# A change to a kernel

A Trainium2 kernel in raw Bass. Each change is traced through the code before it is run; then its result is given, and at the end why.

## The inputs

From the reference program:

~~~python
kernel_name = 'mk_decoder_postln_d2_seqx_r8_83b1b7'
~~~

The reference program's inputs, by name, type and shape:

~~~text
x: float32 [8, 128, 512]
ctx_4096: float32 [8, 128, 512]
L0_attn_Wq: float32 [512, 512]
L0_attn_bq: float32 [512]
L0_attn_Wk: float32 [512, 512]
L0_attn_bk: float32 [512]
L0_attn_Wv: float32 [512, 512]
L0_attn_bv: float32 [512]
L0_attn_Wo: float32 [512, 512]
L0_attn_bo: float32 [512]
L0_ffn_base_W: float32 [512, 512]
L0_ffn_gate_W: float32 [28, 512]
L0_ffn_lora_A: float32 [28, 8, 512]
L0_ffn_lora_B: float32 [28, 512, 8]
L1_attn_Wqkv: float32 [1536, 512]
L1_attn_q_ln_w: float32 [512]
L1_attn_q_ln_b: float32 [512]
L1_attn_k_ln_w: float32 [512]
L1_attn_k_ln_b: float32 [512]
L1_attn_Wout: float32 [512, 512]
L1_xattn_Wq: float32 [1536, 512]
L1_xattn_Wk: float32 [384, 512]
L1_xattn_Wv: float32 [384, 512]
L1_xattn_Wo: float32 [512, 1536]
L1_ffn_A: float32 [8, 16, 512]
L1_ffn_B: float32 [8, 512, 16]
L1_ffn_Wr: float32 [8, 512]
L1_ffn_br: float32 [8]
~~~

## The kernel

This version passes the check below. Parts that the changes do not touch are left out, as marked.

~~~python
from contextlib import ExitStack
import numpy as np
import concourse.bass as bass
from concourse import mybir
F32 = mybir.dt.float32
F32R = mybir.dt.float32r
BF16 = mybir.dt.bfloat16
ALU = mybir.AluOpType
ACT = mybir.ActivationFunctionType
AX = mybir.AxisListType.X
P = 128
B, L, D = 8, 128, 512
KT = D // P
SLOTS = 2
TRIPS = B // SLOTS
LAYERS = 6
# ... lines 17 to 25 left out
XH, XKV, XD = 16, 4, 96
XG = XH // XKV
# ... lines 28 to 32 left out
LH, LR = 8, 16
EPS = 1e-5
# ... lines 35 to 39 left out
def shape_constants():
# ... lines 41 to 56 left out
    hold = lambda m: np.concatenate([m[: L - 1], m[L - 1:].sum(0, keepdims=True)], 0)
# ... lines 58 to 70 left out
    scale, shift = np.zeros((P, 4)), np.zeros((P, 4))
    for which in range(2):
# ... lines 73 to 87 left out
def nth(trip, per_trip, j, before=0):
# ... lines 89 to 96 stand in the diff
        def sb(name, shape, dt=F32):
            at = place[0]
            place[0] += -(-(2 if dt == BF16 else 4) * int(np.prod(shape[1:])) // 32) * 32
            assert place[0] <= ARENA_END, (name, place[0])
            return nc.alloc_sbuf_tensor_at(name, shape, dt, offset=at)
        def sem(name):
            return es.enter_context(nc.semaphore(name))
        def per_slot(name):
            return [sem(f"{name}{s}") for s in range(SLOTS)]
        both = range(SLOTS)
# ... lines 107 to 109 left out
        NL = LH * LR + LH
        WORDS = 32832
        wr = sb("wr", [P, WORDS], F32R)
        def region(at, k, n, parts=P):
# ... lines 114 to 124 left out
        NXG = XG * XD
# ... lines 126 to 136 left out
        w_xq = [region(AT_XQ + g * 2 * KT * NXG, KT, NXG) for g in range(XKV)]
# ... lines 138 to 143 stand in the diff
        table = early("table", [P, 12 * P], SPARE + 32 * P)
        (DX, DC, DCS, DO, DOS, DL, I1, I2, E1, E2, O1, O2) = [table[:, i * P:(i + 1) * P] for i in range(12)]
        br_row = sb("br_row", [P, LH])
        ident = sb("ident", [P, P])
        ident16, causal16 = sb("ident16", [P, P], BF16), sb("causal16", [P, 2, PAD], BF16)
        small = sb("small_sb", [P, 8])
        row_scale, row_shift = small[:, 0:4], small[:, 4:8]
# ... lines 151 to 156 stand in the diff
        st = [sb(f"stats{s}", [P, 176]) for s in both]
        lag2 = [early(f"lag2_{s}", [P, KT, 8], SPARE + 44 * P + 32 * s) for s in both]
        gate2 = [early(f"gate2_{s}", [P, 8], SPARE + 44 * P + 64 + 8 * s) for s in both]
# ... lines 160 to 163 left out
        hTh = sb("hTh", [P, KT, SLOTS, 2, P], F32R)
        hTl = sb("hTl", [P, KT, SLOTS, 2, P], F32R)
        xk_split = sb("xk_split", [XD, SLOTS, 2, XT], F32R)
        bank = [[es.enter_context(nc.psum_tensor(f"bank{s}_{i}", [P, 512], F32)) for i in range(4)] for s in both]
# ... lines 168 to 171 left out
        def xb(trip, s):
            return x_all[:, trip * SLOTS + s, :]
        def view(s, at, n, parts=P):
            return tank[s][0:parts, at:at + n]
# ... lines 176 to 197 left out
        pr = [[view(1 - b % 2, 2048 + 512 * i, 512) for i in range(2)] for b in range(B)]
        pr[1] = sums_of[0][0:2]
# ... lines 200 to 206 stand in the diff
        xpT = [view(s, 2816, XG * XT) for s in both]
# ... lines 208 to 219 stand in the diff
            return xq_banks(trip, g)[0][:, :].rearrange("p (j s t) -> p j s t", j=2, s=SLOTS)
        def third_head(trip, g):
            return xq_banks(trip, g)[1][:, 0:XT].rearrange("p (s t) -> p s t", s=SLOTS)
# ... lines 223 to 231 left out
        w_split = sem("w_split")
        w_hi = sem("w_hi")
        w_hi_rest = sem("w_hi_rest")
# ... lines 235 to 241 stand in the diff
        xT_psum = per_slot("xT_psum")
        xT_hi = per_slot("xT_hi")
        xT_ready = per_slot("xT_ready")
        branch_psum = per_slot("branch_psum")
        ln_var = per_slot("ln_var")
        ln_rstd = per_slot("ln_rstd")
        x_ready = per_slot("x_ready")
# ... lines 249 to 294 left out
        mixture_ready = sem("mixture_ready")
# ... lines 296 to 298 left out
        mixed_ready = per_slot("mixed_ready")
# ... lines 300 to 305 stand in the diff
        xv_psum = per_slot("xv_psum")
# ... lines 307 to 309 left out
        xq_hi = sem("xq_hi")
        xq_ready = sem("xq_ready")
        xk_hi = per_slot("xk_hi")
        xks_ready = per_slot("xks_ready")
        xs_psum = per_slot("xs_psum")
# ... lines 315 to 325 left out
        FREE = len(raw)
# ... lines 327 to 332 left out
        BN, MV, RSTD, SHIFT = slice(0, 6), slice(6, 8), slice(8, 9), slice(9, 10)
        QKBN, QKMV, QKRSTD = slice(12, 24), slice(24, 28), slice(28, 30)
        NEGMAX, ROWMAX, ROWSUM = slice(32, 64), slice(64, 96), slice(96, 128)
        LAGNEG, LAGSUM = slice(128, 132), slice(132, 136)
        TOP2 = slice(136, 144)
        ONE_A, ONE_B, ONE_C = slice(144, 145), slice(145, 146), slice(146, 147)
# ... lines 339 to 352 stand in the diff
            first = c * CH // HT * HT + c % (HT // CH)
# ... lines 354 to 369 left out
        def batch(l, b, per=1, j=1):
            return (l * B + b) * per + j
        def step(l, i, per=1):
# ... lines 373 to 389 left out
        def halved(p):
# ... lines 391 to 396 stand in the diff
            return ap.bitcast(F32)
# ... lines 398 to 411 left out
        def all_tiles(name, at, k, n, parts=P):
# ... lines 413 to 428 left out
                    + [(a["w_al"].rearrange("p k n -> p (k n)"), KT * NL, P, AT_AL, KT * NL)] + all_tiles("w_bl", AT_BL, 1, D))
        PIECES_XQ = [PIECES_XV + KT + j * (KT + NXG // P) for j in range(XKV - 1)]
        PIECES_XO = [PIECES_XQ[g] + KT for g in range(XKV - 1)] + [PIECES_XQ[2] + KT + NXG // P]
        PIECES_FF = PIECES_XO[3] + NXG // P + 2
# ... lines 433 to 439 left out
        def _(sp):
# ... lines 441 to 444 left out
            def fetch(pieces, trip, per_trip, before, which):
                for p, (src, n, parts, _, _) in list(enumerate(pieces))[which]:
                    sp.wait_ge(w_split, nth(trip, per_trip, FREE + p - 1, before))
                    sp.dma_start(raw[p % 2][0:parts, 0:n], src).then_inc(raw_loaded[p % 2], 16)
            def load_context(src, b, s):
                sp.dma_start(cin[s][:, :], row(src, b)).then_inc(c_loaded[s], 16)
# ... lines 451 to 457 stand in the diff
            sp.dma_start(raw_w0(0), a["w0_q"]).then_inc(ld_w0[0], 16)
            for i, n in enumerate(("bq", "bk")):
                sp.dma_start(by_column[i], a[n].partition_broadcast(P)).then_inc(ld_c, 16)
# ... lines 461 to 525 left out
            sp.wait_ge(shift_ready, 2 * B)
            for i, n in enumerate(("qw", "qb", "kw", "kb")):
                sp.dma_start(by_column[i], a[n].partition_broadcast(P)).then_inc(ld_rows, 16)
# ... lines 529 to 541 stand in the diff
        def _(pe):
            mm = nc.tensor.matmul
            def mm3(dst, lhs, rhs, start, stop):
                mm(dst, lhs[1], rhs[0], start=start, stop=False)
                mm(dst, lhs[0], rhs[1], start=False, stop=False)
                return mm(dst, lhs[0], rhs[0], start=False, stop=stop)
            def pair(w, *at):
                return w[0][at], w[1][at]
# ... lines 550 to 563 stand in the diff
                    return
# ... lines 565 to 762 left out
            def mixture_period(k):
# ... lines 764 to 772 left out
# ... lines 773 to 779 stand in the diff
                    shifted_sum(k - 1)
            def gates_and_rank(trip, s):
                pe.wait_ge(xT_ready[s], turned(trip, MOE))
# ... lines 783 to 814 left out
            def cross_kept_values(trip, s, n):
                t = 1 - n
                if n > 0:
# ... lines 818 to 824 stand in the diff
# ... lines 825 to 829 left out
            def cross_q(trip, g, tiles_of_q=range(XG - 1)):
                for j in tiles_of_q:
                    if j == 0:
# ... lines 833 to 838 stand in the diff
                        out_rows = xq_banks(trip, g)[j // 2][:, j % 2 * XT:(j % 2 + 1) * XT]
                        ins = mm3(out_rows, pair(w_xq[g], ALL, k, slice(j * P, (j + 1) * P)),
                                  (hTh[:, k, :, 1, :], hTl[:, k, :, 1, :]), k == 0, k == KT - 1)
                    if j > 0:
                        ins.then_inc(xq_psum, 1)
# ... lines 844 to 873 left out
            def cross_out(trip, s, g):
                pe.wait_ge(xo_ready[s], nth(trip, XKV, g + 1))
                pe.wait_ge(w_split, FREE + PIECES_XO[g] + XG * XD // P)
                n = XG * XD // P
                for m in range(n):
                    ins = mm3(bank[s][3][:, :], (hTh[:, m, s, 0, :], hTl[:, m, s, 0, :]), pair(w_xo, ALL, g * n + m),
                              g == 0 and m == 0, g == XKV - 1 and m == n - 1)
                if g == XKV - 1:
# ... lines 882 to 905 stand in the diff
# ... lines 906 to 937 left out
            pe.wait_ge(w_split, FREE + PIECES_MOE)
            each(gates_and_rank, 0)
            each(base, 0)
# ... lines 941 to 953 stand in the diff
            each(gates_and_rank, 2)
            for i in range(FIRST + 1, FIRST + 3):
# ... lines 956 to 962 stand in the diff
# ... lines 963 to 969 left out
# ... lines 970 to 976 stand in the diff
            ins.then_inc(xT_psum[1], 1)
# ... lines 978 to 989 left out
            pe.wait_ge(w_split, FREE + PIECES_XV + KT)
            for s in (1, 0):
                cross_kept_values(0, s, 0)
# ... lines 993 to 1038 stand in the diff
                copy(x_place(l, b)[0], tiles(m_bank[u % 2][:, :])).then_inc(x_rows_hi, 1)
# ... lines 1040 to 1043 left out
            def qk_split(l, i, b):
# ... lines 1045 to 1050 left out
                for e in range(2):
                    ins = av(qk[b % RING][:, 2 * i + e, :, :], tiles(m_bank[u % 2][:, :]), ACT.Identity,
                             bias=row_shift[:, 2 * i + e:2 * i + e + 1], scale=row_scale[:, 2 * i + e:2 * i + e + 1])
# ... lines 1054 to 1156 left out
            def gated_split(trip, s):
                act.wait_ge(mixedT_psum[s], mix(trip, MOE))
                copy(hTh[0:GH * ER, 0:2, s, 0, :], tiles(bank[s][2][0:GH * ER, 0:2 * P], 2)).then_inc(inner_hi[s], 1)
# ... lines 1160 to 1165 stand in the diff
                elif trip == 0:
                    act.wait_ge(v_ready, batch(1, B - 1))
                copy(hTh[:, :, s, 0, :], tiles(cin[s][:, :])).then_inc(inner_hi[s], 1)
# ... lines 1169 to 1177 left out
            def cross_kept_values(trip, s, n):
# ... lines 1179 to 1183 left out
                copy(xv[s][:, t * NKV:(t + 1) * NKV], bank_of_xv(trip, s, n)[:, 0:NKV]).then_inc(xv_ready[s], 1)
            def cross_q(trip, g):
                n = nth(trip, 2 * XKV, 2 * g)
# ... lines 1187 to 1192 stand in the diff
                act.wait_ge(xq_psum, n + 2)
                copy(fourth[2 * NARROW:XD], third_head(trip, g)[XD:P]).then_inc(xq_fourth, 1)
                copy(hi[:, 2, :, :], third_head(trip, g)[0:XD])
                act.wait_ge(xq_fourth, nth(trip, XKV, g + 1))
                copy(hi[:, 3, :, :], fourth).then_inc(xq_hi, 1)
# ... lines 1198 to 1202 left out
            def cross_probs(trip, s, g):
                if (trip, s, g) == (0, 1, 0):
                    act.wait_ge(xs_psum[s], 2)
                for i in range(2):
                    act.wait_ge(xmax_ready[s], nth(trip, 2 * XKV, 2 * g + i + 1))
                    for j in range(2):
                        h = 2 * i + j
                        ins = av(xp[s][:, h * XT:(h + 1) * XT], bank[s][i][:, j * XT:(j + 1) * XT], ACT.Exp,
                                 bias=st[s][:, NEGMAX.start + h:NEGMAX.start + h + 1], scale=XD ** -0.5,
# ... lines 1212 to 1217 left out
            def route_exp(trip, s):
                act.wait_ge(mixmax_ready[s], mix(trip, FF))
                av(st[s][:, EIGHT], st[s][:, EIGHT], ACT.Exp, bias=st[s][:, ONE_A], scale=1.0,
# ... lines 1221 to 1236 stand in the diff
            for i in range(FIRST, DRAIN + 1):
# ... lines 1238 to 1260 left out
                context_spectrum(3, i)
# ... lines 1262 to 1300 stand in the diff
            attention_step(1, DRAIN + 2)
# ... lines 1302 to 1308 left out
            o_split(1, B - 1)
# ... lines 1310 to 1338 stand in the diff
            for i in range(FREE):
                nc.gpsimd.memset(raw[i][:, 0:1], 0.0).then_inc(w_split, 1)
# ... lines 1341 to 1343 left out
            def steps_done(ins):
                pool_taken[0] += 1
                ins.then_inc(pool_step, 1)
                pool.wait_ge(pool_step, pool_taken[0])
            def hold():
                pool.nop(nofuse=True)
# ... lines 1350 to 1401 left out
            def rstd(y, trip, s):
                pool.wait_ge(ln_var[s], seq(trip, y))
                nc.gpsimd.tensor_tensor(st[s][:, RSTD], st[s][:, MV][:, 1:2], half[:, 0:1], ALU.pow
                                        ).then_inc(ln_rstd[s], 1)
                if y in NORMED_BY_ACT:
                    pool.wait_ge(ln_rstd[s], normed(trip, y, 1))
# ... lines 1408 to 1417 stand in the diff
                nc.gpsimd.tensor_tensor(lo, src, f32(hi), ALU.subtract).then_inc(w_split, 1)
            def split(pieces, p, trip, per_trip, before, alone):
# ... lines 1420 to 1425 left out
            def each(step, *args):
                for s in both:
                    step(*args, s) if step is rstd else step(args[0], s, *args[1:])
# ... lines 1429 to 1558 left out
            for p in range(2 * KT, 2 * KT + XG * XD // P):
                split(rest, p, 0, 0, PIECES_XV, PIECES_ALONE)
# ... lines 1561 to 1575 stand in the diff
# ... lines 1576 to 1578 left out
            def steps_done(y, trip, ins):
                taken[0] += 1
                ins.then_inc(dve_step, 1)
# ... lines 1582 to 1589 stand in the diff
# ... lines 1590 to 1674 left out
            def attention_step(l, i):
# ... lines 1676 to 1695 left out
                for n, kind in enumerate("qk"):
                    if of_step(i, kind) is not None:
# ... lines 1698 to 1706 stand in the diff
                var = st[s][:, MV][:, 1:2]
                v.tensor_scalar(var, var, EPS, None, ALU.add).then_inc(ln_var[s], 1)
# ... lines 1709 to 1744 left out
            def add_mixture(b):
# ... lines 1746 to 1753 left out
                var = st[s][:, LAGMV][:, 1:2]
# ... lines 1755 to 1770 left out
            def gated(trip, s):
# ... lines 1772 to 1775 left out
                steps_done(MOE, trip, v.reciprocal(st[s][:, ONE_C], st[s][:, ONE_B]))
                steps_done(MOE, trip, v.tensor_scalar(e, e, st[s][:, ONE_C], 16.0 / ER, ALU.mult, ALU.mult))
# ... lines 1778 to 1794 stand in the diff
            def cross_split(trip, s, g):
                dve.wait_ge(xk_hi[s], nth(trip, XKV, g + 1))
                v.tensor_tensor(xks[s][1], xkT[s][:, g * XT:(g + 1) * XT], f32(xks[s][0]), ALU.subtract).then_inc(xks_ready[s], 1)
# ... lines 1798 to 1817 left out
            def cross_heads(trip, s, g):
                dve.wait_ge(xo_hi[s], nth(trip, XKV, g + 1))
                n = XG * XD // P
                v.tensor_tensor(hTl[:, 0:n, s, 0, :], tiles(bank[s][0][:, 0:XG * XD], n), f32(hTh[:, 0:n, s, 0, :]), ALU.subtract
                                ).then_inc(xo_ready[s], 1)
# ... lines 1823 to 1829 stand in the diff
                dve.wait_ge(mixexp_ready[s], mix(trip, FF))
# ... lines 1831 to 1868 stand in the diff
# ... lines 1869 to 1882 left out
# ... lines 1883 to 1919 stand in the diff
            weighed(1, B - 2)
# ... lines 1921 to 1929 left out
# ... lines 1930 to 1955 stand in the diff
def kernel(**inputs):
# ... lines 1957 to 1960 left out
    turned = i["ctx_4096"].transpose(0, 2, 1).reshape(B, KT, P, L).transpose(0, 2, 1, 3).reshape(B, P, D)
# ... lines 1962 to 1992 left out
~~~

## The check

Each version is built for the chip and then run in the instruction-level simulator with its race detector on. The run must end, and the outputs must be finite and agree with the reference within bounds. A version can fail by a data race, a semaphore race, a deadlock, NaN or inf, wrong values, a read of memory that it has not written, or a refusal by the build. The simulator fills memory that was never written with NaN and refuses most reads of bytes that still belong to an earlier tile.

## Change 1, to the kernel above

~~~diff
--- before.py
+++ after.py
@@ -89,8 +89,7 @@
     return trip * per_trip + (j + before)
 def decoder(nc, a, out):
     A0, AC, MOE, A1, XA, FF = range(LAYERS)
-    NORMED_BY_ACT = (MOE, FF)
-    TURNED = {MOE: 0, XA: 1, FF: 2}
+    NORMED_BY_ACT = (MOE,)
     es = ExitStack()
     with es:
         place = [ARENA]
@@ -138,6 +137,7 @@
         w_xk = region(AT_XK, KT, NKV)
         w_xv, w_xo = region(AT_XV, KT, NKV), region(AT_XO, NXO, D)
         w_al, w_bl = region(AT_AL, KT, NL), region(AT_BL, 1, D)
+        at_raw = place[0]
         raw = [sb(f"raw{i}", [P, max(PIECE, KT * NL)]) for i in range(2)]
         def early(name, shape, at):
             return nc.alloc_sbuf_tensor_at(name, shape, F32, offset=ARENA + 4 * at)
@@ -151,6 +151,7 @@
         half = sb("half", [P, 2])
         scratch = sb("scratch", [P, H])
         x_all = sb("x_all", [P, B, D])
+        at_cin = place[0]
         cin = [sb(f"cin{s}", [P, D]) for s in both]
         at_tank = place[0]
         tank = [sb(f"tank{s}", [P, TANK]) for s in both]
@@ -200,7 +201,7 @@
         lagv = [view(1 - s, 3072, 512) for s in both]
         lage = [view(1 - s, 3584, 512) for s in both]
         hg = [view(0, 256 * s, NE * ER) for s in both]
-        low = [view(s, 0, P) for s in both]
+        low = [view(0, 3840 + s * P, P) for s in both]
         xkT = [view(s, 0, XKV * XT, XD) for s in both]
         xv = [view(s, 1024, 2 * NKV) for s in both]
         xp = [view(s, 1792, XG * XT) for s in both]
@@ -208,12 +209,14 @@
         xq_parts = [wr[0:XD, at:at + XG * XT].rearrange("p (j s t) -> p j s t", j=XG, s=SLOTS) for at in (AT_AL, AT_BL)]
         first_xq = [nc.alloc_sbuf_tensor_at(f"first_xq{i}", [XD, XG, SLOTS, P], F32R, offset=at_tank + 4 * (TANK + 1792 + i * XG * XT))
                     [:, :, :, :] for i in range(2)]
+        later_xq = [nc.alloc_sbuf_tensor_at(f"later_xq{i}", [XD, XG, SLOTS, P], F32R, offset=at)[:, :, :, :]
+                    for i, at in enumerate((at_raw, at_cin))]
         fourth = view(1, 3840, XT, XD).rearrange("p (s t) -> p s t", s=SLOTS)
         xks = [(xk_split[:, s, 0, :], xk_split[:, s, 1, :]) for s in both]
         places = ([(j * WIDE // P, j * WIDE % P, j, 0, WIDE) for j in range(4)]
                   + [(4 * WIDE // P, j * NARROW, j, WIDE, NARROW) for j in range(4)])
         def xq_of(trip, g):
-            return first_xq if (trip, g) == (0, 0) else xq_parts
+            return later_xq if trip > 0 else first_xq if g == 0 else xq_parts
         def xq_banks(trip, g):
             return bank[0][2], bank[0][0] if (trip, g) == (0, 0) else bank[1][2]
         def two_heads(trip, g):
@@ -235,7 +238,6 @@
         dve_step = sem("dve_step")
         x_loaded = per_slot("x_loaded")
         x_rest = sem("x_rest")
-        ld_small = sem("ld_small")
         c_loaded = per_slot("c_loaded")
         stored = per_slot("stored")
         x_biased = sem("x_biased")
@@ -300,6 +302,13 @@
         mixedT_psum = per_slot("mixedT_psum")
         mixedT_ready = per_slot("mixedT_ready")
         inner_hi = per_slot("inner_hi")
+        low_hi = sem("low_hi")
+        cross_added = sem("cross_added")
+        ff_psum = sem("ff_psum")
+        ff_added = sem("ff_added")
+        ff_var = sem("ff_var")
+        ff_rstd = sem("ff_rstd")
+        ff_ready = sem("ff_ready")
         cT_ready = per_slot("cT_ready")
         xk_psum = sem("xk_psum")
         xk_ready = sem("xk_ready")
@@ -339,14 +348,20 @@
         EIGHT = slice(148, 156)
         LAGBN, LAGMV, LAGRSTD, LAGSHIFT = slice(160, 166), slice(166, 168), slice(168, 169), slice(169, 170)
         def seq(trip, y, j=1):
-            return nth(trip, 1, j, {A0: 0, MOE: 1, A1: 2, XA: 3, FF: 4}[y] * TRIPS)
+            return nth(trip, 1, j, {A0: 0, MOE: 1, A1: 2, XA: 3}[y] * TRIPS)
         def branched(trip, y, j=1):
-            return nth(trip, 1, j, {MOE: 0, XA: 1, FF: 2}[y] * TRIPS)
-        def turned(trip, y, ahead=0):
-            return nth(trip, 1, 1 + ahead, TURNED[y] * TRIPS)
+            return nth(trip, 1, j, {MOE: 0, XA: 1}[y] * TRIPS)
+        def turned(trip, y):
+            if y == MOE:
+                return trip + 1
+            if y == XA:
+                return TRIPS + max(1, 2 * trip)
+            return TRIPS + 2 * trip + (3 if trip + 1 < TRIPS else 2)
+        def inner(trip, y):
+            return nth(trip, 1, 1, {MOE: 0, XA: 1}[y] * TRIPS)
         def normed(trip, y, j):
-            per_trip = [0 if z in (A0, AC, A1) else 2 if z in NORMED_BY_ACT else 1 for z in range(LAYERS)]
-            return nth(trip, per_trip[y], j, TRIPS * sum(per_trip[:y]))
+            per_trip = {MOE: 2, XA: 1}[y]
+            return nth(trip, per_trip, j, {MOE: 0, XA: 2}[y] * TRIPS)
         def one_of(trip):
             return nth(trip, 1, 1)
         def heads_of(c):
@@ -391,6 +406,8 @@
             return len([q for q in HALVED if q < p])
         def shared(i):
             return i // STEPS, i % STEPS % 2, i % STEPS // 2
+        def row_of(trip, s, per=1, j=1):
+            return nth(trip * SLOTS + s, per, j)
         def mix(trip, y):
             return nth(trip, 1, 1, TRIPS if y == FF else 0)
         def f32(ap):
@@ -451,7 +468,7 @@
             def context_used(trip, s):
                 sp.wait_ge(cT_ready[s], one_of(trip))
             def store(trip, s):
-                sp.wait_ge(x_ready[s], seq(trip, FF))
+                sp.wait_ge(ff_ready, row_of(trip, s))
                 sp.dma_start(row(out, trip * SLOTS + s), xb(trip, s)).then_inc(stored[s], 16)
             load_x(0)
             sp.dma_start(ident[:, :], a["masks"][:, 0:P]).then_inc(ld_masks, 16)
@@ -529,13 +546,19 @@
             fetch(pieces, 0, 0, PIECES_A0, slice(B + 4, None))
             self_attention(1)
             fetch(pieces_from_A1(), 0, 0, PIECES_XV, slice(2, None))
-            for t in range(TRIPS - 1):
-                for s in both:
-                    context_used(t, s)
-                    load_context(a["ctxT"], (t + 1) * SLOTS + s, s)
             for t in range(TRIPS):
                 for s in both:
-                    store(t, s)
+                    if t + 1 < TRIPS:
+                        context_used(t, s)
+                        if t > 0:
+                            for e in both:
+                                sp.wait_ge(xs_psum[e], nth(t, 2 * XKV, 2 * XKV))
+                        load_context(a["ctxT"], (t + 1) * SLOTS + s, s)
+                for s in both:
+                    if t > 0:
+                        store(t - 1, s)
+            for s in both:
+                store(TRIPS - 1, s)
             for s in both:
                 sp.wait_ge(stored[s], 16 * TRIPS)
         @block.tensor
@@ -550,14 +573,13 @@
             ALL = slice(None)
             def xT(s, k):
                 return hTh[:, k, s, 1, :], hTl[:, k, s, 1, :]
-            def x_to_features(trip, s, y, ahead, b):
-                t, of = (0, y + 1) if trip + ahead == TRIPS else (trip + ahead, y)
-                if of - 1 == AC:
-                    pe.wait_ge(mixture_ready, t * SLOTS + s + 1)
+            def x_to_features(trip, s, y, b):
+                if y == MOE:
+                    pe.wait_ge(mixture_ready, trip * SLOTS + s + 1)
                 else:
-                    pe.wait_ge(x_ready[s], seq(t, of - 1))
+                    pe.wait_ge(x_ready[s], seq(trip, {XA: A1, FF: XA}[y]))
                 for m in range(KT):
-                    ins = nc.tensor.transpose(bank[s][b][:, m * P:(m + 1) * P], xb(t, s)[:, m * P:(m + 1) * P], ident[:, :])
+                    ins = nc.tensor.transpose(bank[s][b][:, m * P:(m + 1) * P], xb(trip, s)[:, m * P:(m + 1) * P], ident[:, :])
                 ins.then_inc(xT_psum[s], 1)
             def bank_taken(u):
                 if u < 2:
@@ -773,7 +795,7 @@
                 if k == B - 1:
                     pe.wait_ge(ctxf_ready, 2 * B)
                     pe.wait_ge(lagf_ready, 2 * (B - 1))
-                    each(x_to_features, 0, MOE, 0, 2)
+                    each(x_to_features, 0, MOE, 2)
                 if 2 <= k < B - 1:
                     shifted_sum(k - 2)
                 if k >= B - 2:
@@ -818,7 +840,7 @@
                     pe.wait_ge(xv_ready[s], nth(trip, 2, 1))
                     pe.wait_ge(cT_ready[s], one_of(trip))
                 elif trip > 0:
-                    pe.wait_ge(ln_var[s], seq(trip, XA, 0))
+                    pe.wait_ge(cross_added, row_of(trip - 1, s))
                 if trip == 0 and n == 0:
                     pe.wait_ge(exp_ready, step(1, B * STEPS - 1, 2))
                 if trip == 0 and n > 0 and s > 0:
@@ -833,6 +855,8 @@
                         for s in both:
                             pe.wait_ge(xT_ready[s], turned(trip, XA))
                         pe.wait_ge(xq_ready, nth(trip, XKV, g))
+                        if trip > 1 and g == 0:
+                            pe.wait_ge(ff_added, row_of(trip - 2, 1))
                         if g > 0:
                             pe.wait_ge(w_split, FREE + PIECES_XQ[g - 1] + KT)
                     for k in range(KT):
@@ -882,24 +906,21 @@
                     ins.then_inc(branch_psum[s], 1)
             def routes_and_low(trip, s):
                 pe.wait_ge(xT_ready[s], turned(trip, FF))
+                if trip == 0:
+                    pe.wait_ge(w_split, FREE + PIECES_FF)
                 for k in range(KT):
-                    ins = mm3(bank[s][0][:, 0:NL], xT(s, k), pair(w_al, ALL, k), k == 0, k == KT - 1)
+                    ins = mm3(bank[s][2][:, 0:NL], xT(s, k), pair(w_al, ALL, k), k == 0, k == KT - 1)
                 ins.then_inc(mix_psum[s], 1)
             def low_to_rank(trip, s):
                 pe.wait_ge(mixed_ready[s], mix(trip, FF))
                 nc.tensor.transpose(bank[s][2][:, 0:P], low[s], ident[:, :]).then_inc(mixedT_psum[s], 1)
             def heads_out(trip, s):
                 pe.wait_ge(mixedT_ready[s], mix(trip, FF))
-                mm3(bank[s][3][:, :], (hTh[:, 0, s, 0, :], hTl[:, 0, s, 0, :]), pair(w_bl, ALL, 0), True, True).then_inc(branch_psum[s], 1)
+                mm3(bank[s][2][:, :], (hTh[:, KT - 1, s, 0, :], hTl[:, KT - 1, s, 0, :]), pair(w_bl, ALL, 0), True, True
+                    ).then_inc(ff_psum, 1)
             def each(step, trip, *args):
                 for s in both:
                     step(trip, s, *args)
-            def last_layer(trip, more):
-                each(routes_and_low, trip)
-                if more:
-                    each(x_to_features, trip, FF, 1, 1)
-                each(low_to_rank, trip)
-                each(heads_out, trip)
             pe.wait_ge(ld_masks, 16)
             for i in range(FIRST, DRAIN):
                 attention_step(0, i)
@@ -941,13 +962,13 @@
             lag_weights_to_lags(B - 1)
             lag_spectrum(B - 1)
             each(gated_to_rank, 0)
-            each(x_to_features, 0, MOE, 1, 0)
+            each(x_to_features, 1, MOE, 0)
             each(experts_out, 0)
             each(gates_and_rank, 1)
             each(base, 1)
             shifted_sum(B - 1)
             each(gated_to_rank, 1)
-            each(x_to_features, 1, MOE, 1, 0)
+            each(x_to_features, 2, MOE, 0)
             each(experts_out, 1)
             pe.wait_ge(w_split, FREE + PIECES_QKV1)
             attention_step(1, FIRST)
@@ -956,7 +977,7 @@
                 attention_step(1, i)
             each(base, 2)
             each(gated_to_rank, 2)
-            each(x_to_features, 2, MOE, 1, 0)
+            each(x_to_features, 3, MOE, 0)
             each(experts_out, 2)
             for i in range(FIRST + 3, FIRST + 5):
                 attention_step(1, i)
@@ -970,7 +991,7 @@
             maxima_turned(1, B - 1)
             scores(1, DRAIN)
             pe.wait_ge(max_ready, step(1, B * STEPS - 1, 2))
-            x_to_features(0, 0, XA, 0, 2)
+            x_to_features(0, 0, XA, 2)
             pe.wait_ge(x_ready[1], seq(0, A1))
             for m in range(KT):
                 ins = nc.tensor.transpose(bank[0][0][:, m * P:(m + 1) * P], xb(0, 1)[:, m * P:(m + 1) * P], ident[:, :])
@@ -993,46 +1014,56 @@
             cross_kept_values(0, 1, 1)
             attention_out(1, B - 1)
             for trip in range(TRIPS):
-                if trip > 0:
+                more, behind = trip + 1 < TRIPS, trip > 0
+                if behind:
                     cross_q(trip, 0)
                     each(cross_kept_values, trip, 0)
                 cross_keys(trip)
-                if trip > 0:
+                if behind:
                     cross_kept_values(trip, 1, 1)
                 cross_kept_values(trip, 0, 1)
                 for g in range(XKV):
                     each(cross_scores, trip, g)
                     if g + 1 < XKV:
                         cross_q(trip, g + 1)
-                    else:
-                        each(x_to_features, trip, XA, 1, 2)
+                    elif behind:
+                        each(routes_and_low, trip - 1)
                     if g > 0:
                         each(cross_out, trip, g - 1)
+                    if g + 2 == XKV and behind:
+                        pe.wait_ge(xq_ready, nth(trip, XKV, XKV))
+                        each(x_to_features, trip - 1, FF, 2)
                     each(cross_probsT, trip, g)
                     each(cross_values, trip, g)
-                each(cross_out, trip, XKV - 1)
-            pe.wait_ge(w_split, FREE + PIECES_FF)
-            for trip in range(TRIPS - 1):
-                last_layer(trip, True)
-            last_layer(TRIPS - 1, False)
+                if behind:
+                    each(low_to_rank, trip - 1)
+                if more:
+                    each(x_to_features, trip + 1, XA, 1)
+                cross_out(trip, 0, XKV - 1)
+                if behind:
+                    each(heads_out, trip - 1)
+                cross_out(trip, 1, XKV - 1)
+            each(x_to_features, TRIPS - 1, FF, 1)
+            pe.wait_ge(ff_added, row_of(TRIPS - 2, 1))
+            each(routes_and_low, TRIPS - 1)
+            each(low_to_rank, TRIPS - 1)
+            each(heads_out, TRIPS - 1)
         @block.scalar
         def _(act):
             av = nc.scalar.activation
             copy = nc.scalar.copy
-            def xT_split(trip, s, y, ahead, b):
-                act.wait_ge(xT_psum[s], turned(trip, y, ahead))
+            def xT_split(trip, s, y, b):
+                act.wait_ge(xT_psum[s], turned(trip, y))
                 copy(hTh[:, :, s, 1, :], tiles(bank[s][b][:, :])).then_inc(xT_hi[s], 1)
-            def norm_x(y, trip, s):
-                act.wait_ge(ln_rstd[s], normed(trip, y, 2))
+            def norm_x(trip, s):
+                act.wait_ge(ln_rstd[s], normed(trip, MOE, 2))
                 av(xb(trip, s), xb(trip, s), ACT.Identity, bias=st[s][:, SHIFT], scale=st[s][:, RSTD]).then_inc(x_ready[s], 1)
             def split_hi(pieces, p, trip, per_trip, done):
                 src, hi, _ = halves(pieces, p)
                 act.wait_ge(raw_loaded[p % 2], loaded_piece(p, trip, per_trip, done))
                 copy(hi, src).then_inc(w_hi, 1)
-            def close_layer(y, trip):
-                for s in both:
-                    if y in NORMED_BY_ACT:
-                        norm_x(y, trip, s)
+            def close_layer(trip):
+                each(norm_x, trip)
             def x_rows_split(l, b):
                 u = m_uses[l, "x", b]
                 act.wait_ge(m_full[u % 2], u // 2 + 1)
@@ -1160,6 +1191,8 @@
             def context_split(trip, s):
                 act.wait_ge(c_loaded[s], nth(trip, 16, 16, 16 * TRIPS))
                 act.wait_ge(branch_psum[s], branched(trip, XA, 0))
+                if trip > 1:
+                    act.wait_ge(ff_psum, row_of(trip - 2, s))
                 if trip == 0 and s == 0:
                     u = m_uses[1, "o", B - 1]
                     act.wait_ge(m_full[u % 2], u // 2 + 1)
@@ -1187,6 +1220,8 @@
                 hi = xq_of(trip, g)[0]
                 act.wait_ge(xq_psum, n + 1)
                 act.wait_ge(xq_ready, nth(trip, XKV, g))
+                if (trip, g) == (1, 0):
+                    act.wait_ge(w_split, FREE + PIECES_FF)
                 copy(hi[:, 0:2, :, :], two_heads(trip, g)[0:XD])
                 for j in range(2):
                     copy(fourth[j * NARROW:(j + 1) * NARROW], two_heads(trip, g)[XD:P, j])
@@ -1221,16 +1256,13 @@
                    accum_out=st[s][:, ONE_B]).then_inc(mixexp_ready[s], 1)
             def low_split(trip, s):
                 act.wait_ge(mixedT_psum[s], mix(trip, FF))
-                copy(hTh[:, 0, s, 0, :], bank[s][2][:, 0:P]).then_inc(inner_hi[s], 1)
+                copy(hTh[:, KT - 1, s, 0, :], bank[s][2][:, 0:P]).then_inc(low_hi, 1)
+            def ff_norm(trip, s):
+                act.wait_ge(ff_rstd, row_of(trip, s, 2, 2))
+                av(xb(trip, s), xb(trip, s), ACT.Identity, bias=st[s][:, LAGSHIFT], scale=st[s][:, LAGRSTD]).then_inc(ff_ready, 1)
             def each(step, trip, *args):
                 for s in both:
                     step(trip, s, *args)
-            def last_layer(trip, more):
-                each(route_exp, trip)
-                if more:
-                    each(xT_split, trip, FF, 1, 1)
-                each(low_split, trip)
-                close_layer(FF, trip)
             x_rows_split(0, 0)
             for i in range(2):
                 first_weights(i)
@@ -1262,39 +1294,39 @@
             piece_hi(4)
             for k in range(2, B):
                 mixture_period(k)
-            each(xT_split, 0, MOE, 0, 2)
+            each(xT_split, 0, MOE, 2)
             lag_weights(B - 1)
             norm_mixture(B - 4)
             each(gate_exp, 0)
             lag_weightsT(B - 1)
             lag_spectrum(B - 1)
             each(gated_split, 0)
-            each(xT_split, 0, MOE, 1, 0)
+            each(xT_split, 1, MOE, 0)
             norm_mixture(B - 3)
-            close_layer(MOE, 0)
+            close_layer(0)
             each(gate_exp, 1)
             each(gated_split, 1)
-            each(xT_split, 1, MOE, 1, 0)
+            each(xT_split, 2, MOE, 0)
             norm_mixture(B - 2)
             norm_mixture(B - 1)
             attention_step(1, FIRST)
-            close_layer(MOE, 1)
+            close_layer(1)
             each(gate_exp, 2)
             for i in range(FIRST + 1, FIRST + 3):
                 attention_step(1, i)
             each(gated_split, 2)
-            each(xT_split, 2, MOE, 1, 0)
+            each(xT_split, 3, MOE, 0)
             for i in range(FIRST + 3, FIRST + 5):
                 attention_step(1, i)
-            close_layer(MOE, 2)
+            close_layer(2)
             each(gate_exp, 3)
             for i in range(FIRST + 5, FIRST + 7):
                 attention_step(1, i)
             each(gated_split, 3)
-            close_layer(MOE, 3)
+            close_layer(3)
             for i in range(START + 1, DRAIN + 1):
                 attention_step(1, i)
-            xT_split(0, 0, XA, 0, 2)
+            xT_split(0, 0, XA, 2)
             act.wait_ge(xT_psum[1], turned(0, XA))
             copy(hTh[:, :, 1, 1, :], tiles(bank[0][0][:, :])).then_inc(xT_hi[1], 1)
             attention_step(1, DRAIN + 1)
@@ -1310,29 +1342,39 @@
             cross_kept_values(0, 1, 1)
             context_split(0, 0)
             for trip in range(TRIPS):
-                if trip > 0:
+                more, behind = trip + 1 < TRIPS, trip > 0
+                if behind:
                     each(context_split, trip)
                     cross_q(trip, 0)
                     each(cross_kept_values, trip, 0)
                 cross_keys(trip)
                 each(cross_split, trip, 0)
-                if trip > 0:
+                if behind:
                     cross_kept_values(trip, 1, 1)
                 cross_kept_values(trip, 0, 1)
+                if trip > 1:
+                    each(ff_norm, trip - 2)
                 for g in range(XKV):
                     each(cross_probs, trip, g)
                     if g + 1 < XKV:
                         cross_q(trip, g + 1)
-                    else:
-                        each(xT_split, trip, XA, 1, 2)
+                    elif behind:
+                        each(route_exp, trip - 1)
                     for s in both:
                         if g + 1 < XKV:
                             cross_split(trip, s, g + 1)
+                        if g + 2 == XKV and behind and s == 0:
+                            each(xT_split, trip - 1, FF, 2)
                         cross_heads(trip, s, g)
-                close_layer(XA, trip)
-            for trip in range(TRIPS - 1):
-                last_layer(trip, True)
-            last_layer(TRIPS - 1, False)
+                if behind:
+                    each(low_split, trip - 1)
+                if more:
+                    each(xT_split, trip + 1, XA, 1)
+            each(xT_split, TRIPS - 1, FF, 1)
+            each(ff_norm, TRIPS - 2)
+            each(route_exp, TRIPS - 1)
+            each(low_split, TRIPS - 1)
+            each(ff_norm, TRIPS - 1)
         @block.gpsimd
         def _(pool):
             nc.gpsimd.memset(half[:, :], -0.5).then_inc(consts_ready, 1)
@@ -1408,10 +1450,13 @@
                     hold()
                     nc.gpsimd.tensor_scalar(st[s][:, SHIFT], st[s][:, MV][:, 0:1], st[s][:, RSTD], -1.0, ALU.mult, ALU.mult
                                             ).then_inc(ln_rstd[s], 1)
-            def rstd_qk(trip, s):
-                pool.wait_ge(qk_var[s], one_of(trip))
-                nc.gpsimd.tensor_tensor(st[s][:, QKRSTD], st[s][:, QKMV].rearrange("p (a b) -> p a b", b=2)[:, :, 1],
-                                        half[:, 0:2], ALU.pow).then_inc(qk_rstd[s], 1)
+            def ff_rows(trip, s):
+                pool.wait_ge(ff_var, row_of(trip, s))
+                nc.gpsimd.tensor_tensor(st[s][:, LAGRSTD], st[s][:, LAGMV][:, 1:2], half[:, 0:1], ALU.pow).then_inc(ff_rstd, 1)
+                pool.wait_ge(ff_rstd, row_of(trip, s, 2, 1))
+                hold()
+                nc.gpsimd.tensor_scalar(st[s][:, LAGSHIFT], st[s][:, LAGMV][:, 0:1], st[s][:, LAGRSTD], -1.0, ALU.mult, ALU.mult
+                                        ).then_inc(ff_rstd, 1)
             def split_lo(pieces, p, trip, per_trip, done):
                 src, hi, lo = halves(pieces, p)
                 pool.wait_ge(w_hi, nth(trip, per_trip, p + 1, done))
@@ -1561,15 +1606,16 @@
             norm_rows(A1, B - 1)
             for p in range(2 * KT + XG * XD // P, len(rest) - 2):
                 split(rest, p, 0, 0, PIECES_XV, PIECES_ALONE)
-            for trip in range(TRIPS - 1):
-                each(rstd, XA, trip)
             for s in both:
-                pool.wait_ge(xs_psum[s], 2 * XKV * TRIPS)
+                pool.wait_ge(xs_psum[s], 2 * XKV)
             for p in range(len(rest) - 2, len(rest)):
                 split(rest, p, 0, 0, PIECES_XV, PIECES_ALONE)
-            each(rstd, XA, TRIPS - 1)
             for trip in range(TRIPS):
-                each(rstd, FF, trip)
+                if 0 < trip < TRIPS - 1:
+                    each(ff_rows, trip - 1)
+                each(rstd, XA, trip)
+            each(ff_rows, TRIPS - 2)
+            each(ff_rows, TRIPS - 1)
         @block.vector
         def _(dve):
             v = nc.vector
@@ -1582,8 +1628,8 @@
                 dve.wait_ge(dve_step, taken[0])
             def hold():
                 dve.nop(nofuse=True)
-            def xT_split(trip, s, y, ahead, b):
-                dve.wait_ge(xT_hi[s], turned(trip, y, ahead))
+            def xT_split(trip, s, y, b):
+                dve.wait_ge(xT_hi[s], turned(trip, y))
                 v.tensor_tensor(hTl[:, :, s, 1, :], tiles(bank[s][b][:, :]), f32(hTh[:, :, s, 1, :]), ALU.subtract
                                 ).then_inc(xT_ready[s], 1)
             def x_rows_rest(l, b):
@@ -1698,9 +1744,17 @@
                         (biased, clipped)[l](n, b + 2)
                         if l == 1 and i < 0:
                             token_moments(n, b + 2)
-            def residual(y, trip, s, at):
-                dve.wait_ge(branch_psum[s], branched(trip, y))
-                steps_done(y, trip, v.tensor_tensor(xb(trip, s), bank[s][at][:, :], xb(trip, s), ALU.add))
+            def residual(trip, s):
+                dve.wait_ge(branch_psum[s], branched(trip, MOE))
+                steps_done(MOE, trip, v.tensor_tensor(xb(trip, s), bank[s][3][:, :], xb(trip, s), ALU.add))
+                moments(MOE, trip, s)
+            def cross_add(trip, s):
+                dve.wait_ge(branch_psum[s], branched(trip, XA))
+                v.tensor_tensor(xb(trip, s), bank[s][3][:, :], xb(trip, s), ALU.add).then_inc(cross_added, 1)
+            def cross_moments(trip, s):
+                dve.wait_ge(cross_added, row_of(trip, s))
+                moments(XA, trip, s)
+            def moments(y, trip, s):
                 steps_done(y, trip, v.bn_stats(st[s][:, BN], xb(trip, s)))
                 hold()
                 steps_done(y, trip, v.bn_aggr(st[s][:, MV], st[s][:, BN]))
@@ -1778,17 +1832,20 @@
                 v.tensor_tensor(hg[s].rearrange("p (e r) -> p e r", e=NE), bank[s][0][:, NE:NG].rearrange("p (e r) -> p e r", e=NE),
                                 e.unsqueeze(2).broadcast_to([P, NE, ER]), ALU.mult).then_inc(mixed_ready[s], 1)
             def gated_split(trip, s):
-                dve.wait_ge(inner_hi[s], turned(trip, MOE))
+                dve.wait_ge(inner_hi[s], inner(trip, MOE))
                 n = GH * ER
                 v.tensor_tensor(hTl[0:n, 0:2, s, 0, :], tiles(bank[s][2][0:n, 0:2 * P], 2), f32(hTh[0:n, 0:2, s, 0, :]),
                                 ALU.subtract).then_inc(mixedT_ready[s], 1)
             def context_split(trip, s):
-                dve.wait_ge(inner_hi[s], turned(trip, XA))
+                dve.wait_ge(inner_hi[s], inner(trip, XA))
                 v.tensor_tensor(hTl[:, :, s, 0, :], tiles(cin[s][:, :]), f32(hTh[:, :, s, 0, :]), ALU.subtract
                                 ).then_inc(cT_ready[s], 1)
             def cross_q(trip, g):
                 hi, lo = xq_of(trip, g)
                 dve.wait_ge(xq_hi, nth(trip, XKV, g + 1))
+                if trip > 0 and g == 0:
+                    for s in both:
+                        dve.wait_ge(cT_ready[s], one_of(trip))
                 v.tensor_tensor(lo[:, 0:2, :, :], two_heads(trip, g)[0:XD], f32(hi[:, 0:2, :, :]), ALU.subtract)
                 v.tensor_tensor(lo[:, 2, :, :], third_head(trip, g)[0:XD], f32(hi[:, 2, :, :]), ALU.subtract)
                 v.tensor_tensor(lo[:, 3, :, :], fourth, f32(hi[:, 3, :, :]), ALU.subtract).then_inc(xq_ready, 1)
@@ -1823,7 +1880,7 @@
             def routes(trip, s):
                 dve.wait_ge(mix_psum[s], mix(trip, FF))
                 e = st[s][:, EIGHT]
-                steps_done(FF, trip, v.tensor_tensor(e, bank[s][0][:, LH * LR:NL], br_row[:, :], ALU.add))
+                steps_done(FF, trip, v.tensor_tensor(e, bank[s][2][:, LH * LR:NL], br_row[:, :], ALU.add))
                 steps_done(FF, trip, v.tensor_reduce(st[s][:, ONE_C], e, AX, ALU.max))
                 v.tensor_scalar(st[s][:, ONE_A], st[s][:, ONE_C], -1.0, None, ALU.mult).then_inc(mixmax_ready[s], 1)
             def routed(trip, s):
@@ -1831,38 +1888,36 @@
                 e = st[s][:, EIGHT]
                 steps_done(FF, trip, v.reciprocal(st[s][:, ONE_C], st[s][:, ONE_B]))
                 steps_done(FF, trip, v.tensor_scalar(e, e, st[s][:, ONE_C], LH * 32.0 / LR, ALU.mult, ALU.mult))
-                v.tensor_tensor(low[s].rearrange("p (h r) -> p h r", h=LH), bank[s][0][:, 0:LH * LR].rearrange("p (h r) -> p h r", h=LH),
+                v.tensor_tensor(low[s].rearrange("p (h r) -> p h r", h=LH), bank[s][2][:, 0:LH * LR].rearrange("p (h r) -> p h r", h=LH),
                                 e.unsqueeze(2).broadcast_to([P, LH, LR]), ALU.mult).then_inc(mixed_ready[s], 1)
             def low_split(trip, s):
-                dve.wait_ge(inner_hi[s], turned(trip, FF))
-                v.tensor_tensor(hTl[:, 0, s, 0, :], bank[s][2][:, 0:P], f32(hTh[:, 0, s, 0, :]), ALU.subtract
+                dve.wait_ge(low_hi, row_of(trip, s))
+                v.tensor_tensor(hTl[:, KT - 1, s, 0, :], bank[s][2][:, 0:P], f32(hTh[:, KT - 1, s, 0, :]), ALU.subtract
                                 ).then_inc(mixedT_ready[s], 1)
+            def ff_add(trip, s):
+                dve.wait_ge(ff_psum, row_of(trip, s))
+                v.tensor_tensor(xb(trip, s), bank[s][2][:, :], xb(trip, s), ALU.add).then_inc(ff_added, 1)
+            def ff_moments(trip, s):
+                dve.wait_ge(ff_added, row_of(trip, s))
+                steps_done(FF, trip, v.bn_stats(st[s][:, LAGBN], xb(trip, s)))
+                steps_done(FF, trip, v.bn_aggr(st[s][:, LAGMV], st[s][:, LAGBN]))
+                var = st[s][:, LAGMV][:, 1:2]
+                v.tensor_scalar(var, var, EPS, None, ALU.add).then_inc(ff_var, 1)
             def each(step, trip, *args):
                 for s in both:
                     step(trip, s, *args)
-            def norm_x(y, trip, s):
-                dve.wait_ge(ln_rstd[s], normed(trip, y, 1))
+            def norm_x_of_cross(trip, s):
+                dve.wait_ge(ln_rstd[s], normed(trip, XA, 1))
                 v.tensor_scalar(xb(trip, s), xb(trip, s), st[s][:, MV][:, 0:1], st[s][:, RSTD], ALU.subtract, ALU.mult
                                 ).then_inc(x_ready[s], 1)
-            def close_layer(y, trip, at):
-                for s in both:
-                    residual(y, trip, s, at)
-                for s in both:
-                    if y not in NORMED_BY_ACT:
-                        norm_x(y, trip, s)
+            def close_layer(trip):
+                each(residual, trip)
             x_rows_rest(0, 0)
             for i in range(2):
                 first_weights(i)
             dve.wait_ge(ld_masks, 16)
             dve.wait_ge(ld_c, 16 * EARLY)
             tables()
-            def last_layer(trip, more):
-                each(routes, trip)
-                each(routed, trip)
-                if more:
-                    each(xT_split, trip, FF, 1, 1)
-                each(low_split, trip)
-                close_layer(FF, trip, 3)
             for i in range(FIRST, DRAIN + 1):
                 attention_step(0, i)
             sums_turned(0, B - 2)
@@ -1883,37 +1938,37 @@
             for k in range(2, B):
                 mixture_period(k)
             add_mixture(B - 3)
-            each(xT_split, 0, MOE, 0, 2)
+            each(xT_split, 0, MOE, 2)
             each(top_gates, 0)
             add_mixture(B - 2)
             each(gated, 0)
             each(gated_split, 0)
-            each(xT_split, 0, MOE, 1, 0)
-            close_layer(MOE, 0, 3)
+            each(xT_split, 1, MOE, 0)
+            close_layer(0)
             each(top_gates, 1)
             each(gated, 1)
             add_mixture(B - 1)
             each(gated_split, 1)
-            each(xT_split, 1, MOE, 1, 0)
+            each(xT_split, 2, MOE, 0)
             attention_step(1, FIRST)
-            close_layer(MOE, 1, 3)
+            close_layer(1)
             each(top_gates, 2)
             for i in range(FIRST + 1, FIRST + 3):
                 attention_step(1, i)
             each(gated, 2)
             each(gated_split, 2)
-            each(xT_split, 2, MOE, 1, 0)
-            close_layer(MOE, 2, 3)
+            each(xT_split, 3, MOE, 0)
+            close_layer(2)
             for i in range(FIRST + 3, FIRST + 5):
                 attention_step(1, i)
             each(top_gates, 3)
             each(gated, 3)
             attention_step(1, FIRST + 5)
             each(gated_split, 3)
-            close_layer(MOE, 3, 3)
+            close_layer(3)
             for i in range(START, DRAIN + 1):
                 attention_step(1, i)
-            xT_split(0, 0, XA, 0, 2)
+            xT_split(0, 0, XA, 2)
             dve.wait_ge(xT_hi[1], turned(0, XA))
             v.tensor_tensor(hTl[:, :, 1, 1, :], tiles(bank[0][0][:, :]), f32(hTh[:, :, 1, 1, :]), ALU.subtract).then_inc(xT_ready[1], 1)
             sums_turned(1, B - 2)
@@ -1930,26 +1985,50 @@
             context_split(0, 0)
             row_moments(1, B - 1)
             for trip in range(TRIPS):
-                if trip > 0:
+                more, behind = trip + 1 < TRIPS, trip > 0
+                if behind:
                     each(context_split, trip)
+                    each(norm_x_of_cross, trip - 1)
                     cross_q(trip, 0)
                 each(cross_split, trip, 0)
                 for g in range(XKV):
                     each(cross_max, trip, g)
+                    if g + 1 == XKV and behind:
+                        each(routes, trip - 1)
                     each(cross_norm, trip, g)
+                    if g + 1 < XKV:
+                        cross_q(trip, g + 1)
                     each(cross_probsT, trip, g)
-                    if g + 1 == XKV:
-                        each(xT_split, trip, XA, 1, 2)
-                    else:
-                        cross_q(trip, g + 1)
+                    if g + 1 == XKV and behind:
+                        each(routed, trip - 1)
                     for s in both:
                         if g + 1 < XKV:
                             cross_split(trip, s, g + 1)
+                        if g + 2 == XKV and behind:
+                            xT_split(trip - 1, s, FF, 2)
                         cross_heads(trip, s, g)
-                close_layer(XA, trip, 3)
-            for trip in range(TRIPS - 1):
-                last_layer(trip, True)
-            last_layer(TRIPS - 1, False)
+                if behind:
+                    each(low_split, trip - 1)
+                if more:
+                    each(xT_split, trip + 1, XA, 1)
+                    if behind:
+                        each(ff_add, trip - 1)
+                    each(cross_add, trip)
+                    if behind:
+                        each(ff_moments, trip - 1)
+                    each(cross_moments, trip)
+            for s in both:
+                cross_add(TRIPS - 1, s)
+                cross_moments(TRIPS - 1, s)
+            each(norm_x_of_cross, TRIPS - 1)
+            each(ff_add, TRIPS - 2)
+            each(xT_split, TRIPS - 1, FF, 1)
+            each(ff_moments, TRIPS - 2)
+            each(routes, TRIPS - 1)
+            each(routed, TRIPS - 1)
+            each(low_split, TRIPS - 1)
+            each(ff_add, TRIPS - 1)
+            each(ff_moments, TRIPS - 1)
 def features_first(w):
     n, k = w.shape
     return np.ascontiguousarray(w.T.reshape(k // P, P, n).transpose(1, 0, 2))
~~~

### Trace

1. Hunks in order.
 - `NORMED_BY_ACT` loses FF; `TURNED` goes.
 - `at_raw` and `at_cin` are recorded. `low` moves to tank 0, columns 3840 on.
 - `later_xq` aliases raw and cin, and `xq_of` picks it for every trip > 0.
 - `ld_small` goes. `low_hi`, `cross_added`, `ff_psum`, `ff_added`, `ff_var`, `ff_rstd` and `ff_ready` come.
 - `seq`, `branched`, `turned`, `inner`, `normed` and `row_of` are recounted.
 - SP interleaves context loads with stores.
 - PE, ACT, Pool and DVE run FF of trip-1 inside the cross loop of trip. Routes, rank and FF output use bank [s][2], the rank uses hTh/hTl tile KT-1, and FF statistics use the LAG columns.
 - DVE `cross_q(g+1)` moves ahead of `cross_probsT`.

2. Space of `later_xq`. Each is 4·2·128·4 = 4096 bytes on 96 partitions. cin is two tiles of 512·4 = 2048 bytes, exactly 4096. raw is two tiles of at least KT*NL = 4·136 = 544 words, 4352 bytes. Both fit, and no arena space is added.

3. Is raw still in use when hi is first written? ACT at (1,0) waits `w_split >= FREE + PIECES_FF`, which counts every piece including w_al and w_bl. Pool reads raw before that increment and SP's loads precede it. Can the wait be met? Pool needs `xs_psum[s] >= 2*XKV` = 8, met by trip 0's last scores. SP's last fetch waits only for the piece two earlier, which Pool splits before its `xs_psum` wait. It can be met.
 The same wait of 8 frees AT_AL and AT_BL: `xq_parts` now serves only trip 0, g = 1..3.

4. Is cin free when lo is written? DVE `cross_q(t,0)` waits `cT_ready[s] >= t+1` for both slots. That increment follows DVE's read of cin, which itself waited on ACT's copy through `inner_hi`.
 In the other direction, the load for trip 2 (t=1) waits `xs_psum[e] >= 16` for both e, so all score matmuls of trip 1 have read lo. At t=2 the value is 24. At t=0 no lo is there yet. Each load waits for both slots, which matters because lo spans both cin tiles.
 Between groups, ACT and DVE rewrite hi and lo only after `xq_psum` of the next group, issued after the previous scores; PE matmuls complete in program order, as the Trainium skill's TensorE page says.

5. `turned` against the real increments of `xT_psum[s]`. MOE gives 1..4 and XA0 gives 5 = 4+max(1,0). Trip 0: XA1 is 6. Trip 1: FF0 is 7 = 4+0+3, XA2 is 8. Trip 2: FF1 is 9, XA3 is 10. Trip 3: FF2 is 11 = 4+4+3. Tail: FF3 is 12 = 4+6+2. All agree.
 `inner`: MOE 1..4, XA 5..8, with the rank now on `low_hi`. `normed`: MOE takes 8 in all, XA starts at 9. `branched` and `seq` simply lose FF.

6. Bank [s][2]. At g=2 PE waits `xq_ready >= 4t+4`, so q of group 3 has left both [0][2] and [1][2], before the FF transposes. `routes_and_low` at g=3 waits `xT_ready`, after both readers. `low_to_rank` waits `mixed_ready`, after `routed` read the bank. `heads_out` waits `mixedT_ready`, after ACT and DVE read the transpose.
 Next writer: `cross_q(2,0)` waits `ff_added >= row_of(0,1)` = 2, `cross_q(3,0)` waits 4, and the tail `routes_and_low` waits `row_of(2,1)` = 6. Every handover has a wait.

7. Bank [s][1] now takes XA and the last FF transposes. Scores and exponentials use it earlier. The lines placing probsT are left out, but PE has issued both `cross_values` of g=3 by then, whose input needs the copies finished. The next trip's `cross_q` waits `xT_ready` for both slots before keys or scores follow. Bank 3 is protected by `cross_added >= row_of(t-1,s)` in place of `ln_var`, which now directly follows the read of that bank.

8. hTh/hTl tile 3, part 0: `cross_heads` writes only tiles 0..2 (n = 384/128). `low_split` writes tile 3 after `mixedT_psum`, later on PE than keys and kept values, the context readers. The next context copy waits `branch_psum` and `ff_psum >= row_of(t-2,s)`: at trip 2 slot 1 that is 2, the second `heads_out(0)`. Part 1 is rewritten by FF after the last `cross_q`, and by XA after `routes_and_low`, both in PE order.

9. LAG columns. Could `ff_moments(1)` overwrite LAGMV before Pool read trip 0's? Pool runs `ff_rows(0)` before `rstd(XA,1)`, and DVE waited on the latter in `norm_x_of_cross(1)`. For `ff_moments(3)`, DVE needs `mixexp_ready` from ACT's `route_exp(3)`, queued after `ff_norm(2)`, which waited for all of `ff_rows(2)`. LAGRSTD is rewritten by `ff_rows(1)` only after the end of DVE's trip 2, which depends on ACT work behind `ff_norm(0)`; ACT is strict FIFO. `ff_rstd` counts two per row, matching `row_of(trip, s, 2, 2)`.

10. `low`: both slots occupy tank 0, 3840..4095, while `fourth` is in tank 1. The printed cross views end at 2816 + 4·256 = 3840. `lage` ends at 4096 but belongs to the finished lag phase.

11. Does any queue order cycle?
 - Group 2, trip 1: PE scores(2), q(3), out(1), wait `xq_ready` 8, FF transposes, probsT. DVE max, norm, q(3), probsT. ACT probs, q(3), split, xT_split. DVE's moved `cross_q` is what lets PE pass; consistent.
 - Group 3: DVE `routes` needs PE's `routes_and_low`, issued before probsT; ACT `route_exp` follows its probs, so `cross_norm` is not held.
 - End: PE low_to_rank, XA transposes, out(0), heads_out, out(1). DVE low_split, xT_split, ff_add, cross_add.
 - Pool: rstd 0; ff 0, rstd 1; ff 1, rstd 2; rstd 3; ff 2; ff 3. DVE produces in that order.
 - SP: loads for trip 2 precede `store(0)`, whose `ff_norm(0)` sits in ACT's trip 2 after the loads are consumed.
 - Tail: DVE norm(3), ff_add(2), xT_split, ff_moments(2), routes(3), against ACT xT_split, ff_norm(2), route_exp(3). No cycle.

12. xb rows: FF transposes wait `x_ready` at `seq(trip, XA)`; `ff_add` follows `ff_psum`; `bn_stats` waits `ff_added`; `ff_norm` follows Pool; the store waits `ff_ready` at `row_of`. Arithmetic is unchanged: Identity with scale rstd and bias -mean·rstd. Pool's `each` passes `ff_rows(trip, s)` correctly.

13. Weighing: no fault found. The riskiest new access is lo over cin, closed by SP's `xs_psum[e]` waits and DVE's two `cT_ready` waits. Residual doubt lies in the left-out lines: cross key and probsT banks, other users of tank 0, and any remaining use of removed names. The forecast is a pass.

Verdict before the run: it passes the check (chance of passing: 83 in 100).

### Result

The version passed the check. It also gave the right result on a Trainium2 chip.

## Why change 1 passed

A near version failed with a data race:

~~~text
RaceCondition: Single-core race (core 0)
WRITE(later_xq1_104) without proper synchronization with prior op READ(cin0_61) which is DVE instruction #901, but this WRITE is only synchronized with DVE instructions through #900.
Prior Instruction I-12261 : DVE TensorTensor wait:S[inner_hi0]>=6 out=[dt.float32r@hTl_79_set:[[2048, 128], [512, 4], [1, 128]]] in=[dt.float32@cin0_61_set:[[512, 128], [1, 512]], dt.float32@hTh_78_set:[[2048, 128], [512, 4], [1, 128]]] op=AluOpType.subtract  update:S[cT_ready0]++1
[cut]
~~~

From that version to this one:

~~~diff
--- before.py
+++ after.py
@@ -1844,4 +1844,7 @@
                 hi, lo = xq_of(trip, g)
                 dve.wait_ge(xq_hi, nth(trip, XKV, g + 1))
+                if trip > 0 and g == 0:
+                    for s in both:
+                        dve.wait_ge(cT_ready[s], one_of(trip))
                 v.tensor_tensor(lo[:, 0:2, :, :], two_heads(trip, g)[0:XD], f32(hi[:, 0:2, :, :]), ALU.subtract)
                 v.tensor_tensor(lo[:, 2, :, :], third_head(trip, g)[0:XD], f32(hi[:, 2, :, :]), ALU.subtract)
~~~

The place easiest to break is the new alias. `later_xq` puts q's lo half at `at_cin`, over both `cin` tiles: 4·2·128·4 = 4096 bytes against two tiles of 512·4 = 2048. For every trip > 0, `lo` is therefore written where DVE's `context_split` has just read the context.

Both instructions are on DVE, the read earlier in the queue than the write, but queue order does not count as completion. The near version's message says so: the write to `later_xq1_104` is ordered with DVE "only" through #900, while the read of `cin0_61` is #901, the `TensorTensor` that waits `inner_hi0` >= 6 and increments `cT_ready0`. The count 6 is `inner(1, XA)` = 4 + 2, so this is trip 1.

The lines that differ, `dve.wait_ge(cT_ready[s], one_of(trip))` for both slots under `trip > 0 and g == 0`, wait on that very increment. Both slots are waited for because `lo` spans both tiles. ACT's earlier read of `cin` is covered through `inner_hi`.

In the other direction SP waits `xs_psum[e]` at `nth(t, 2 * XKV, 2 * XKV)` for both slots before reloading, 16 at t = 1 and 24 at t = 2, so the score matmuls have finished with `lo`.

The deciding rule comes from the message; the Trainium skill's VectorE page likewise says the DRAIN is no data-visibility fence. The near version on a chip: not run.

The trace in hindsight. The forecast was right. Step 4 decided it: it named the `cin` overlap, DVE's read, and the two-slot `cT_ready` wait that closes it, with the reload side closed by `xs_psum` 16 and 24. Recounted: `xT_psum` values 5 to 12, `ff_added` 2, 4 and 6, and the two raw tiles of at least 4352 bytes together agree with the code. Step 7 rested on left-out lines for where probsT goes; step 10 spoke only for the printed tank views, and step 13 kept both as doubts. The pass settles them for the simulator, and the separate chip run gave the right result.

To carry over. When a change aliases a new tile over a buffer that the same engine reads just before, check for a wait or an explicit drain that covers that read's completion, for every slot the alias spans; program order on VectorE was not accepted as enough.
